# A change to a kernel

A Trainium2 kernel in raw Bass. Each change is traced through the code before it is run; then its result is given, and at the end why.

## The inputs

From the reference program:

~~~python
kernel_name = 'mk_xattn_ffn_d1_seqx_r4_7d3f17'
~~~

The reference program's inputs, by name, type and shape:

~~~text
x: float32 [2, 512, 1024]
ctx_4096: float32 [2, 1024, 1024]
L0_xattn_Wq: float32 [1024, 4096]
L0_xattn_Wk: float32 [1024, 1024]
L0_xattn_Wv: float32 [1024, 1024]
L0_xattn_Wo: float32 [4096, 1024]
L0_xattn_q_norm_w: float32 [128]
L0_xattn_k_norm_w: float32 [128]
L0_ffn_A: float32 [64, 16, 1024]
L0_ffn_B: float32 [64, 1024, 16]
L0_ffn_Wr: float32 [64, 1024]
~~~

## The kernel

This version passes the check below. Parts that the changes do not touch are left out, as marked.

~~~python
import concourse.bass as bass
from concourse import mybir
from contextlib import ExitStack
F32 = mybir.dt.float32
F32R = mybir.dt.float32r
ACT = mybir.ActivationFunctionType
ALU = mybir.AluOpType
AX = mybir.AxisListType
P = 128
NB = 2
SQ = 512
SC = 1024
SK = SC + SQ
D = 1024
DC = D // P
HEADS = 32
KVH = 8
DH = 128
GRP = HEADS // KVH
QT = SQ // P
KT = SK // P
CW = 512
HPC = CW // DH
LN_EPS = 1e-5
RMS_EPS = 1e-6
EXPERTS = 64
RANK = 16
KR = EXPERTS * RANK
GATE_SCALE = 32.0 / RANK
def split_matmul(nc, out, w_hi, w_lo, x_hi, x_lo, start, stop):
    nc.tensor.matmul(out, w_hi, x_hi, start=start, stop=False)
    nc.tensor.matmul(out, w_hi, x_lo, start=False, stop=False)
    return nc.tensor.matmul(out, w_lo, x_hi, start=False, stop=stop)
def projections(nc, x, ctx_t, w_kvq, q_norm, k_norm, ident, k_s, v_s, q_s):
    NKV = KVH // HPC
    NQC = HEADS // HPC
    CTX_PIECE = 256
    PIECE = DC * CTX_PIECE
    WROWS = PIECE // CW
    WP = DC // WROWS
    CP = SC // CTX_PIECE
    UNITS = 2 * NKV * KT + NQC * QT
    NORMS = NKV * KT + NQC * QT
    VUNITS = NKV * KT
    ITEMS = CP + WP * (2 * NKV + NQC)
    K_UNITS = NKV * KT
    LAST = UNITS - 1
    with ExitStack() as ctx:
        def sb(name, shape, dt=F32):
            return ctx.enter_context(nc.sbuf_tensor(name, shape, dt))
        def sem(name):
            return ctx.enter_context(nc.semaphore(name))
# ... lines 53 to 56 left out
        stage = sb("stage_a", [P, 2, PIECE])
# ... lines 58 to 68 left out
        ps_u = ctx.enter_context(nc.psum_tensor("ps_u", [P, 4, CW], F32))
        ps_t = ctx.enter_context(nc.psum_tensor("ps_t", [P, 2, CW], F32))
        ps_x = ctx.enter_context(nc.psum_tensor("ps_x", [P, 2, CW], F32))
        s_stage = [sem("a_stage0"), sem("a_stage1")]
        s_hi = sem("a_hi")
        s_lo = sem("a_lo")
# ... lines 75 to 95 left out
        s_xlo = sem("a_xlo")
# ... lines 97 to 100 left out
        W_READY = {0: 3, 1: CP + 2 * WP, 2: CP + 3 * WP, 3: CP + 4 * WP}
        C_READY = [2, 4, 5, 6]
        SHARED = 3
        def split_target(kind, ci, p):
            if kind == "w":
                rows = slice(p * WROWS, (p + 1) * WROWS)
                return w_hi[:, ci % 2, rows, :], w_lo[:, ci % 2, rows, :]
            cols = slice(p * CTX_PIECE, (p + 1) * CTX_PIECE)
            return kv_hi[:, :, cols], kv_lo[:, :, cols]
        @block.sync
        def _(sp):
            def load(item, free, src):
                sp.wait_ge(s_lo, free)
                sp.dma_start(stage[:, item % 2, :].rearrange("p (j n) -> p j n", j=src.shape[1]),
                             src).then_inc(s_stage[item % 2], 16)
# ... lines 116 to 144 left out
            def split(item, ready, done, free, hi, lo):
                raw = stage[:, item % 2, :].rearrange("p (j n) -> p j n", j=hi.shape[1])
                pool.wait_ge(s_stage[item % 2], ready)
                pool.wait_ge(s_unit, free)
                pool.sem_inc(s_carry, 1)
                nc.gpsimd.tensor_scalar(hi, raw, 1.0, 1.0, ALU.mult, ALU.mult).then_inc(s_hi, 1)
                pool.wait_ge(s_hi, done)
                nc.gpsimd.tensor_tensor(lo, raw, hi.bitcast(F32), ALU.subtract).then_inc(s_lo, 1)
# ... lines 153 to 176 left out
        def unit_plan():
            return ([("k", c, t) for c in range(NKV) for t in range(KT)]
                    + [("v", NKV + c, t) for c in range(NKV) for t in range(KT)])
        PLAN = unit_plan()
# ... lines 181 to 186 left out
            def product(u, wbuf, t, rest_ready=None):
                cols = slice(t * P, (t + 1) * P)
                for j in range(DC):
                    if rest_ready is not None and j == WROWS:
                        pe.wait_ge(s_lo, rest_ready)
                    last = split_matmul(nc, ps_u[:, u % 4, :], kv_hi[:, j, cols], kv_lo[:, j, cols],
                                        w_hi[:, wbuf, j, :], w_lo[:, wbuf, j, :], j == 0, j == DC - 1)
                last.then_inc(s_unit, 1)
            def transposes(m, ready, free):
                pe.wait_ge(s_kn, ready)
                pe.wait_ge(s_ev, free)
                for h in range(HPC):
                    last = nc.tensor.transpose(ps_t[:, m % 2, h * P:(h + 1) * P], kn[:, m % 2, h * P:(h + 1) * P],
                                               ident[:, :])
                last.then_inc(s_tr, 1)
# ... lines 202 to 258 left out
            def square(u, m, ready):
                act.wait_ge(s_unit, ready)
                nc.scalar.activation(sq[:, m % 2, :], ps_u[:, u % 4, :], ACT.Square).then_inc(s_sq, 1)
            def root(m, ready):
                act.wait_ge(s_var, ready)
                nc.scalar.activation(ss[:, m % 2, 1, :], ss[:, m % 2, 0, :], ACT.Sqrt).then_inc(s_sqrt, 1)
            def copy_out(m, ready, stored, weight):
                act.wait_ge(s_tr, ready)
                act.wait_ge(s_st[m % 2], stored)
                nc.scalar.activation(ev[:, m % 2, :], ps_t[:, m % 2, :], ACT.Copy, scale=weight).then_inc(s_ev, 1)
            def store(m, ready, dst):
                act.wait_ge(s_ev, ready)
                act.dma_start(dst, ev[:, m % 2, :].rearrange("d (h t) -> d h t", h=HPC)).then_inc(s_st[m % 2], 16)
# ... lines 272 to 304 left out
                    def out_block(r):
                        m = K_UNITS + r
                        copy_out(m, b * NORMS + j * (2 * QT) + (NORMS + m + 1),
                                 b * (8 * NORMS) + j * (16 * QT) + 16 * (m // 2 + 1), wqs[:, 0:1])
                        store(m, b * NORMS + j * (2 * QT) + (NORMS + m + 1),
                              q_s[bass.ds(j * (2 * HPC) + (r // QT) * HPC, HPC), bass.ds(b, 1), :,
                                  (r % QT) * P:(r % QT + 1) * P].rearrange("h o d t -> d (h o) t"))
# ... lines 312 to 327 left out
        def _(dve):
# ... lines 329 to 353 left out
            DV = 2 * NORMS + 4 * QT
# ... lines 355 to 390 left out
def attention(nc, k_s, v_s, q_s, wo, x, acc, ident):
    BLK = QT * (SK // CW)
    NBLK = SK // CW
    BODY = NB * GRP * BLK
    HB = NB * GRP
    TILES = HB * QT
    LAG_E, LAG_T, LAG_V = 3, BLK + 2, BLK + 4
    LAG_RB = BLK + 6
    LAG_O = LAG_V + BLK - 1
    RB = 4
    N_WO = QT * (D // CW)
    with ExitStack() as ctx:
        def sb(name, shape, dt=F32):
            return ctx.enter_context(nc.sbuf_tensor(name, shape, dt))
        def sem(name):
            return ctx.enter_context(nc.semaphore(name))
# ... lines 407 to 414 left out
        stage = sb("stage_b", [P, 2, SK])
# ... lines 416 to 418 left out
        o_hi = sb("o_hi", [P, GRP, SQ], F32R)
        o_lo = sb("o_lo", [P, GRP, SQ], F32R)
# ... lines 421 to 426 left out
        ps_s = ctx.enter_context(nc.psum_tensor("ps_s", [P, RB, CW], F32))
        ps_p = ctx.enter_context(nc.psum_tensor("ps_p", [P, 2, CW], F32))
        ps_o = ctx.enter_context(nc.psum_tensor("ps_o", [P, SQ], F32))
        ps_m = ctx.enter_context(nc.psum_tensor("ps_m", [P, CW], F32))
# ... lines 431 to 433 left out
        s_hi = sem("b_hi")
        s_lo = sem("b_lo")
# ... lines 436 to 447 left out
        s_o = sem("b_o")
# ... lines 449 to 451 left out
        s_add = sem("b_add")
        block = ctx.enter_context(nc.Block())
        ITEMS = [("k", 0), ("q", 0), ("q", 1), ("v", 0), ("k", 1), ("q", 2), ("v", 1), ("q", 3),
                 ("w", 0), ("w", 1), ("w", 2), ("w", 3), ("q", 4), ("q", 5), ("q", 6), ("q", 7)]
        NI = len(ITEMS)
        DONE = {it: i + 1 for i, it in enumerate(ITEMS)}
        assert NI % 2 == 0
        WO_SLOTS = {LAG_V + GRP * BLK + 4 + u + d: (b, u)
                    for b, d in ((0, 0), (1, GRP * BLK - BODY)) for u in range(N_WO)}
        WO_FIRST = [s for s, (b, u) in WO_SLOTS.items() if u == 0]
        WO_ALL = NB * N_WO
        SHARED = 3
        def split_operands(i):
            kind, n = ITEMS[i]
            if kind == "k":
                return k_hi[:, n, :], k_lo[:, n, :], stage[:, i % 2, :]
            if kind == "v":
                return (v_hi[:, n, :, :].rearrange("p t d -> p (t d)"), v_lo[:, n, :, :].rearrange("p t d -> p (t d)"),
                        stage[:, i % 2, :])
            if kind == "q":
                return q_hi[:, n % 2, :], q_lo[:, n % 2, :], stage[:, i % 2, 0:SQ]
            return wo_hi[:, n, :], wo_lo[:, n, :], stage[:, i % 2, 0:D]
        @block.sync
        def _(sp):
            with sp.Fori(0, KVH) as g:
                for i, (kind, n) in enumerate(ITEMS):
                    sp.wait_ge(s_lo, g * NI + (NI + i - 1))
                    if kind == "k":
                        dst, src = stage[:, i % 2, :], k_s[bass.ds(g, 1), n, :, :].rearrange("o d t -> d (o t)")
# ... lines 481 to 486 left out
                    else:
                        dst, src = stage[:, i % 2, 0:D], wo[bass.ds(g * (GRP * DH) + n * DH, DH), :]
                    sp.dma_start(dst, src).then_inc(s_stage[i % 2], 16)
        @block.gpsimd
        def _(pool):
            pool.sem_inc(s_lo, NI)
            def run(g):
                for i, (kind, n) in enumerate(ITEMS):
                    if isinstance(g, int) and i < SHARED:
                        continue
                    pool.wait_ge(s_stage[i % 2], g * (8 * NI) + 16 * (i // 2 + 1))
                    if kind == "k":
                        pool.wait_ge(s_score, g * BODY + (n + 1) * GRP * BLK)
                    elif kind == "v":
                        pool.wait_ge(s_pv, g * BODY + (n + 1) * GRP * BLK)
                    elif kind == "q":
                        pool.wait_ge(s_score, g * BODY + (BODY + (n - 1) * BLK))
                    else:
                        pool.wait_ge(s_wo, g * (NB * N_WO) + NB * N_WO)
                    hi, lo, raw = split_operands(i)
                    pool.sem_inc(s_carry, 1)
                    nc.gpsimd.tensor_scalar(hi, raw, 1.0, 1.0, ALU.mult, ALU.mult).then_inc(s_hi, 1)
                    pool.wait_ge(s_hi, g * NI + i + 1)
                    nc.gpsimd.tensor_tensor(lo, raw, hi.bitcast(F32), ALU.subtract).then_inc(s_lo, 1)
            pool.wait_ge(s_lo, NI + SHARED)
            run(0)
            with pool.Fori(1, KVH) as g:
                run(g)
        def exists(k, s):
            return not (isinstance(k, int) and (k == 0 and s < 0 or k == KVH and s >= 0))
        def wo_exists(k, s):
            return not (isinstance(k, int) and (k == 0 and WO_SLOTS[s][0] == 1 or k == KVH and WO_SLOTS[s][0] == 0))
        def slots(k):
            return range(BODY if not (isinstance(k, int) and k == KVH) else 2 * BLK + 8)
        @block.tensor
        def _(pe):
            pe.sem_inc(s_score, BODY)
            pe.sem_inc(s_pv, BODY)
            pe.sem_inc(s_wo, NB * N_WO)
            pe.sem_inc(s_tr, BODY)
            def run(k):
                for s in slots(k):
                    if exists(k, s):
                        n, i, c = s // BLK, (s % BLK) // NBLK, s % NBLK
                        if s % (GRP * BLK) == 0:
                            pe.wait_ge(s_lo, k * NI + (NI + DONE["k", n // GRP]))
                        if s % BLK == 0:
                            pe.wait_ge(s_lo, k * NI + (NI + DONE["q", n]))
                        pe.wait_ge(s_exp, k * BODY + (BODY + s - RB + 1))
                        qs, ks, b = slice(i * P, (i + 1) * P), slice(c * CW, (c + 1) * CW), n // GRP
# ... lines 537 to 539 left out
                    if exists(k, y):
                        n, j = y // BLK % HB, y % BLK
                        if y % (GRP * BLK) == 0:
                            pe.wait_ge(s_lo, k * NI + (NI + DONE["v", n // GRP]))
                        if j == 0:
                            pe.wait_ge(s_o, k * HB + (HB + y // BLK))
                        pe.wait_ge(s_plo, k * BODY + (BODY + y + 1))
                        split_matmul(nc, ps_o[:, :], v_hi[:, n // GRP, j, :], v_lo[:, n // GRP, j, :],
                                     pt_hi[:, j % 2, :], pt_lo[:, j % 2, :], j == 0, j == BLK - 1).then_inc(s_pv, 1)
                    y = s - LAG_T
                    if exists(k, y):
# ... lines 551 to 554 left out
                        for i in range(QT):
                            last = nc.tensor.transpose(ps_p[:, j % 2, i * P:(i + 1) * P],
                                                       pr[:, n % 2, i, j * P:(j + 1) * P], ident[:, :])
                        last.then_inc(s_tr, 1)
                    y = s - LAG_RB
                    if y % BLK == 0 and exists(k, y):
                        n = y // BLK % HB
                        before = -N_WO if s < WO_FIRST[1] else 0 if s < WO_FIRST[0] else N_WO
                        pe.wait_ge(s_ri, k * HB + (y // BLK + 1))
                        pe.wait_ge(s_on, k * HB + (HB + y // BLK))
                        pe.wait_ge(s_add, k * WO_ALL + (WO_ALL + before))
                        for i in range(QT):
                            last = nc.tensor.transpose(ps_m[:, i * P:(i + 1) * P],
                                                       ri[:, n % 2, i:i + 1].to_broadcast([P, P]), ident[:, :])
                        last.then_inc(s_rb, 1)
                    if s in WO_SLOTS and wo_exists(k, s):
                        b, u = WO_SLOTS[s]
                        before = u - b * N_WO
                        if u == 0:
                            y = (s - LAG_RB) // BLK
                            if not exists(k, y):
                                y = -1
                            pe.wait_ge(s_on, k * HB + (HB + y + 1))
                            pe.wait_ge(s_olo, k * HB + (HB + (GRP if b == 0 else 0)))
                            if b == 0:
                                pe.wait_ge(s_lo, k * NI + (NI + DONE["w", GRP - 1]))
                        else:
                            pe.wait_ge(s_add, k * WO_ALL + (WO_ALL + before))
                        qs, ws = slice(u // 2 * P, (u // 2 + 1) * P), slice(u % 2 * CW, (u % 2 + 1) * CW)
                        for h in range(GRP):
                            last = split_matmul(nc, ps_m[:, :], o_hi[:, h, qs], o_lo[:, h, qs],
                                                wo_hi[:, h, ws], wo_lo[:, h, ws], h == 0, h == GRP - 1)
                        last.then_inc(s_wo, 1)
            run(0)
            with pe.Fori(1, KVH) as k:
                run(k)
            run(KVH)
        @block.scalar
        def _(act):
            act.sem_inc(s_exp, BODY)
            act.sem_inc(s_on, HB)
            for i in range(SHARED):
                hi, lo, raw = split_operands(i)
                act.wait_ge(s_stage[i % 2], 16 * (i // 2 + 1))
                nc.scalar.activation(hi, raw, ACT.Copy).then_inc(s_hi, 1)
            def run(k):
                for s in slots(k):
                    if isinstance(k, int) and k == 0 and s == 2 * BLK:
                        act.dma_start(acc[:, :, :], x.rearrange("(t p) d -> p t d", p=P)).then_inc(s_acc, 16)
                    y = s - LAG_E
                    if exists(k, y):
                        n, i, c = y // BLK % HB, (y % BLK) // NBLK, y % NBLK
                        if y % BLK == 0:
                            pr_free = k * BODY + (BODY + (y // BLK - 1) * BLK)
                            act.wait_ge(s_tr, pr_free)
                        act.wait_ge(s_nm, k * TILES + (y // NBLK + 1))
                        nc.scalar.activation(pr[:, n % 2, i, c * CW:(c + 1) * CW], ps_s[:, y % RB, :], ACT.Exp,
                                             bias=nm[:, n % 2, i:i + 1],
                                             accum_out=rs[:, n % 2, i, c:c + 1]).then_inc(s_exp, 1)
                    y = s - LAG_O - 1
                    if y % BLK == 0 and exists(k, y):
                        h = y // BLK % GRP
                        if h == 0:
                            act.wait_ge(s_wo, k * WO_ALL + (WO_ALL + y // BLK // GRP * N_WO))
                        act.wait_ge(s_o, k * HB + (HB + y // BLK + 1))
                        nc.scalar.activation(o_hi[:, h, :], on[:, :], ACT.Copy).then_inc(s_ohi, 1)
                    y = s - LAG_RB - 1
                    if y % BLK == 0 and exists(k, y):
                        act.wait_ge(s_olo, k * HB + (HB + y // BLK))
                        act.wait_ge(s_rb, k * HB + (y // BLK + 1))
                        nc.scalar.activation(on[:, :], ps_m[:, :], ACT.Copy).then_inc(s_on, 1)
                    y = s - LAG_T
                    if exists(k, y):
                        j = y % BLK
                        act.wait_ge(s_pv, k * BODY + (BODY + y - 1))
                        act.wait_ge(s_tr, k * BODY + (BODY + y + 1))
                        nc.scalar.activation(pt_hi[:, j % 2, :], ps_p[:, j % 2, :], ACT.Copy).then_inc(s_phi, 1)
            run(0)
            with act.Fori(1, KVH) as k:
# ... lines 634 to 636 left out
        def _(dve):
# ... lines 638 to 641 left out
            for i in range(SHARED):
                hi, lo, raw = split_operands(i)
                dve.wait_ge(s_hi, i + 1)
                nc.vector.tensor_tensor(lo, raw, hi.bitcast(F32), ALU.subtract).then_inc(s_lo, 1)
            def run(k):
                for s in slots(k):
                    y = s - LAG_O
                    if y % BLK == 0 and exists(k, y):
                        dve.wait_ge(s_pv, k * BODY + (BODY + y + BLK))
                        dve.wait_ge(s_on, k * HB + (HB + y // BLK + 1))
                        nc.vector.tensor_tensor(on[:, :], ps_o[:, :], on[:, :], ALU.mult).then_inc(s_o, 1)
                    if exists(k, s):
                        n, i, c = s // BLK, (s % BLK) // NBLK, s % NBLK
                        dve.wait_ge(s_score, k * BODY + (BODY + s + 1))
                        nc.vector.reduce_max(mx[:, n % 2, i, c:c + 1], ps_s[:, s % RB, :], AX.X).then_inc(s_max, 1)
                        if c == NBLK - 1:
                            dve.wait_ge(s_max, k * BODY + s + 1)
                            nc.vector.tensor_reduce(nm[:, n % 2, i:i + 1], mx[:, n % 2, i, :], AX.X, ALU.max,
                                                    negate=True).then_inc(s_nm, 1)
                    y = s - LAG_T
                    if exists(k, y):
                        j = y % BLK
                        dve.wait_ge(s_phi, k * BODY + (y + 1))
                        nc.vector.tensor_tensor(pt_lo[:, j % 2, :], ps_p[:, j % 2, :], pt_hi[:, j % 2, :].bitcast(F32),
                                                ALU.subtract).then_inc(s_plo, 1)
                    y = s - LAG_RB + 2
                    if y % BLK == 0 and exists(k, y):
                        n = y // BLK % HB
                        dve.wait_ge(s_exp, k * BODY + (BODY + y + BLK))
                        nc.vector.tensor_reduce(rt[:, n % 2, :], rs[:, n % 2, :, :], AX.X, ALU.add).then_inc(s_rt, 1)
                    y = s - LAG_RB + 1
                    if y % BLK == 0 and exists(k, y):
                        n = y // BLK % HB
                        dve.wait_ge(s_rt, k * HB + (y // BLK + 1))
                        nc.vector.reciprocal(ri[:, n % 2, :], rt[:, n % 2, :]).then_inc(s_ri, 1)
                    y = s - LAG_O - 2
                    if y % BLK == 0 and exists(k, y):
                        h = y // BLK % GRP
                        dve.wait_ge(s_ohi, k * HB + (y // BLK + 1))
                        nc.vector.tensor_tensor(o_lo[:, h, :], on[:, :], o_hi[:, h, :].bitcast(F32),
                                                ALU.subtract).then_inc(s_olo, 1)
                    if s in WO_SLOTS and wo_exists(k, s):
                        b, u = WO_SLOTS[s]
                        if isinstance(k, int) and k == 0 and u == 0:
                            dve.wait_ge(s_acc, 16)
                        dve.wait_ge(s_wo, k * WO_ALL + (WO_ALL + u - b * N_WO + 1))
                        part = acc[:, b * QT + u // 2, u % 2 * CW:(u % 2 + 1) * CW]
                        nc.vector.tensor_tensor(part, part, ps_m[:, :], ALU.add).then_inc(s_add, 1)
            run(0)
            with dve.Fori(1, KVH) as k:
                run(k)
            run(KVH)
def experts(nc, a_t, b_r, wr_t, acc, ident, out):
    TOP = 8
    TAKEN = -3.0e38
    MC = KR // P
    RC = P // EXPERTS
    NE = D // CW
    NV = QT * NE
    with ExitStack() as ctx:
        def sb(name, shape, dt=F32):
            return ctx.enter_context(nc.sbuf_tensor(name, shape, dt))
        def sem(name):
            return ctx.enter_context(nc.semaphore(name))
        y_hi = sb("y_hi", [P, DC, SQ], F32R)
        y_lo = sb("y_lo", [P, DC, SQ], F32R)
        h_hi = sb("h_hi", [P, MC, SQ], F32R)
        h_lo = sb("h_lo", [P, MC, SQ], F32R)
        b_hi = sb("b_hi", [P, MC, D], F32R)
        b_lo = sb("b_lo", [P, MC, D], F32R)
        a_hi = sb("a_hi", [P, 2, DC, P], F32R)
        a_lo = sb("a_lo", [P, 2, DC, P], F32R)
        wr_hi = sb("wr_hi", [P, DC, EXPERTS], F32R)
        wr_lo = sb("wr_lo", [P, DC, EXPERTS], F32R)
        stage = sb("stage_c", [P, 2, D])
        yn = sb("yn", [P, 2, D])
        gx = sb("gx", [P, SQ])
        hg = sb("hg", [P, 2, SQ])
        gates = sb("gates", [P, QT, P])
        ln_st = sb("ln_st_c", [P, NE, 6])
        ln_mv = sb("ln_mv_c", [P, 2])
        ln_r = sb("ln_r_c", [P, 2])
        sc = sb("sc", [P, EXPERTS])
        sc2 = sb("sc2", [P, EXPERTS])
        z = sb("z", [P, 2, EXPERTS])
        best = sb("best", [P, 2, TOP])
        row = sb("row", [P, 3])
        ps_x = ctx.enter_context(nc.psum_tensor("ps_xc", [P, NE, CW], F32))
        ps_h = ctx.enter_context(nc.psum_tensor("ps_h", [P, 2, SQ], F32))
        ps_y = ctx.enter_context(nc.psum_tensor("ps_y", [P, 2, CW], F32))
        ps_g = ctx.enter_context(nc.psum_tensor("ps_g", [P, SQ], F32))
        ps_r = ctx.enter_context(nc.psum_tensor("ps_r", [P, EXPERTS], F32))
        s_stage = [sem("c_stage0"), sem("c_stage1")]
        s_hi = sem("c_hi")
        s_bhi = sem("c_bhi")
        s_lo = sem("c_lo")
        s_dv = sem("c_dv")
        s_var = sem("c_var")
        s_root = sem("c_root")
        s_yn = sem("c_yn")
        s_xtr = sem("c_xtr")
        s_xhi = sem("c_xhi")
        s_xlo = sem("c_xlo")
        s_r = sem("c_r")
        s_sc = sem("c_sc")
        s_rmax = sem("c_rmax")
        s_e = sem("c_e")
        s_gate = sem("c_gate")
        s_h = sem("c_h")
        s_g = sem("c_g")
        s_gx = sem("c_gx")
        s_hg = sem("c_hg")
        s_hhi = sem("c_hhi")
        s_hlo = sem("c_hlo")
# ... lines 756 to 759 left out
        ITEMS = [("r", 0, 0), ("a", 0, 0)]
        for m in range(MC):
            if m + 1 < MC:
                ITEMS.append(("a", 0, m + 1))
            ITEMS.append(("b", 0, m))
        ITEMS += [("a", 1, m) for m in range(MC)]
        AT = {it: i for i, it in enumerate(ITEMS)}
        def landed(eng, i):
            eng.wait_ge(s_stage[i % 2], 16 * (i // 2 + 1))
        LN_STEPS = ["n0", "n1", "t0", "n2", "t1", "n3", "t2", "t3", "r0", "r1", "r2", "r3"]
        STEPS = [(s[0], 0, int(s[1])) for s in LN_STEPS]
        STEPS += [("h", 0, m) for m in range(MC + 1)]
        between = [["n0"], ["n1", "t0"], ["n2", "t1"], ["n3", "t2"], ["t3", "r0"], ["r1"], ["r2"], ["r3"]]
        for v in range(NV):
            STEPS += [("y", 0, v)] + [(s[0], 1, int(s[1])) for s in between[v]]
        STEPS += [("h", 1, m) for m in range(MC + 1)] + [("y", 1, v) for v in range(NV)]
        @block.sync
        def _(sp):
            a_view = a_t.rearrange("(j p) n -> p j n", p=P)
            for i, (kind, b, m) in enumerate(ITEMS):
                if i >= 2:
                    sp.wait_ge(s_lo, i - 1)
                if kind == "r":
                    dst = stage[:, i % 2, 0:DC * EXPERTS].rearrange("p (j n) -> p j n", j=DC)
                    src = wr_t.rearrange("(j p) n -> p j n", p=P)
                elif kind == "a":
                    dst = stage[:, i % 2, :].rearrange("p (j n) -> p j n", j=DC)
                    src = a_view[:, :, m * P:(m + 1) * P]
                else:
                    dst, src = stage[:, i % 2, :], b_r[m * P:(m + 1) * P, :]
                sp.dma_start(dst, src).then_inc(s_stage[i % 2], 16)
        @block.gpsimd
        def _(pool):
            n_hi = 0
            for i, (kind, b, m) in enumerate(ITEMS):
                raw = stage[:, i % 2, :]
                if kind == "b":
                    pool.wait_ge(s_bhi, m + 1)
                    nc.gpsimd.tensor_tensor(b_lo[:, m, :], raw, b_hi[:, m, :].bitcast(F32), ALU.subtract)\
                        .then_inc(s_lo, 1)
                    continue
                landed(pool, i)
                if kind == "r":
                    hi, lo, raw = wr_hi[:, :, :], wr_lo[:, :, :], stage[:, i % 2, 0:DC * EXPERTS]
                else:
                    hi, lo = a_hi[:, m % 2, :, :], a_lo[:, m % 2, :, :]
                    if b * MC + m >= 2:
                        pool.wait_ge(s_h, b * MC + m - 1)
                hi, lo = hi.rearrange("p j n -> p (j n)"), lo.rearrange("p j n -> p (j n)")
                nc.gpsimd.tensor_scalar(hi, raw, 1.0, 1.0, ALU.mult, ALU.mult).then_inc(s_hi, 1)
                n_hi += 1
                pool.wait_ge(s_hi, n_hi)
                nc.gpsimd.tensor_tensor(lo, raw, hi.bitcast(F32), ALU.subtract).then_inc(s_lo, 1)
        @block.tensor
        def _(pe):
            for kind, b, n in STEPS:
                if kind == "t":
                    t = b * QT + n
                    pe.wait_ge(s_yn, t + 1)
                    for e in range(NE):
                        if t:
                            pe.wait_ge(s_xlo, NE * (t - 1) + e + 1)
                        for j in range(HPC):
                            c = e * HPC + j
                            last = nc.tensor.transpose(ps_x[:, e, j * P:(j + 1) * P],
                                                       yn[:, t % 2, c * P:(c + 1) * P], ident[:, :])
                        last.then_inc(s_xtr, 1)
                elif kind == "r":
                    t = b * QT + n
                    if t == 0:
                        pe.wait_ge(s_lo, AT["r", 0, 0] + 1)
                    else:
                        pe.wait_ge(s_sc, t)
                    pe.wait_ge(s_xlo, NE * (t + 1))
                    cols = slice(n * P, (n + 1) * P)
                    for j in range(DC):
                        last = split_matmul(nc, ps_r[:, :], y_hi[:, j, cols], y_lo[:, j, cols],
                                            wr_hi[:, j, :], wr_lo[:, j, :], j == 0, j == DC - 1)
                    last.then_inc(s_r, 1)
                elif kind == "h":
                    if n < MC:
                        q = b * MC + n
                        pe.wait_ge(s_lo, AT["a", b, n] + 1)
                        if q >= 2:
                            pe.wait_ge(s_hg, q - 1)
                        for j in range(DC):
                            last = split_matmul(nc, ps_h[:, n % 2, :], a_hi[:, n % 2, j, :], a_lo[:, n % 2, j, :],
                                                y_hi[:, j, :], y_lo[:, j, :], j == 0, j == DC - 1)
                        last.then_inc(s_h, 1)
                    if n == 0:
                        pe.wait_ge(s_gate, RC * QT * (b + 1))
                        if b:
                            pe.wait_ge(s_gx, b)
                        for i in range(QT):
                            last = nc.tensor.transpose(ps_g[:, i * P:(i + 1) * P], gates[:, i, :], ident[:, :])
                        last.then_inc(s_g, 1)
                elif kind == "y":
                    q = b * NV + n
                    i, e = n // NE, n % NE
                    if n == 0:
                        pe.wait_ge(s_hlo, MC * (b + 1))
                        if b == 0:
                            pe.wait_ge(s_lo, AT["b", 0, MC - 1] + 1)
                    if q >= 2:
                        pe.wait_ge(s_ot, q - 1)
                    rows, cols = slice(i * P, (i + 1) * P), slice(e * CW, (e + 1) * CW)
                    for m in range(MC):
                        last = split_matmul(nc, ps_y[:, n % 2, :], h_hi[:, m, rows], h_lo[:, m, rows],
                                            b_hi[:, m, cols], b_lo[:, m, cols], m == 0, m == MC - 1)
                    last.then_inc(s_y, 1)
        @block.scalar
        def _(act):
            for kind, b, n in STEPS:
                t = b * QT + n
# ... lines 874 to 876 left out
                elif kind == "t":
                    if b == 1 and n == 0:
                        act.wait_ge(s_h, MC)
                    for e in range(NE):
                        act.wait_ge(s_xtr, NE * t + e + 1)
                        nc.scalar.activation(y_hi[:, e * HPC:(e + 1) * HPC, n * P:(n + 1) * P],
                                             ps_x[:, e, :].rearrange("p (j t) -> p j t", j=HPC), ACT.Copy)\
                            .then_inc(s_xhi, 1)
                elif kind == "r":
                    act.wait_ge(s_rmax, t + 1)
                    nc.scalar.activation(z[:, 1, :], sc[:, :], ACT.Exp, bias=row[:, 0:1]).then_inc(s_e, 1)
                elif kind == "h":
                    if n > 0:
                        m = n - 1
                        q = b * MC + m
                        if m == 0:
                            act.wait_ge(s_g, b + 1)
                            if b:
                                act.wait_ge(s_hg, MC)
                            nc.scalar.activation(gx[:, :], ps_g[:, :], ACT.Copy).then_inc(s_gx, 1)
                        if b == 1 and m == 0:
                            act.wait_ge(s_y, NV)
                        act.wait_ge(s_hg, q + 1)
                        nc.scalar.activation(h_hi[:, m, :], hg[:, m % 2, :], ACT.Copy).then_inc(s_hhi, 1)
                        if b == 0:
                            landed(act, AT["b", 0, m])
                            nc.scalar.activation(b_hi[:, m, :], stage[:, AT["b", 0, m] % 2, :], ACT.Copy)\
                                .then_inc(s_bhi, 1)
                elif kind == "y":
                    q = b * NV + n
                    act.wait_ge(s_ot, q + 1)
                    act.dma_start(out[(b * QT + n // NE) * P:(b * QT + n // NE + 1) * P,
                                      n % NE * CW:(n % NE + 1) * CW],
                                  acc[:, b * QT + n // NE, n % NE * CW:(n % NE + 1) * CW]).then_inc(s_out, 16)
            act.wait_ge(s_out, 16 * NB * NV)
        @block.vector
        def _(dve):
            links = [0]
            def link(ins):
                links[0] += 1
                ins.then_inc(s_dv, 1)
                dve.wait_ge(s_dv, links[0])
            for kind, b, n in STEPS:
                t = b * QT + n
                if kind == "n":
# ... lines 922 to 925 left out
                    link(nc.vector.bn_aggr(ln_mv[:, :], ln_st[:, :, :]))
                    nc.vector.tensor_scalar(ln_mv[:, 1:2], ln_mv[:, 1:2], LN_EPS, None, ALU.add).then_inc(s_var, 1)
                    dve.wait_ge(s_root, t + 1)
                    link(nc.vector.reciprocal(ln_r[:, 1:2], ln_r[:, 0:1]))
                    if t >= 2:
                        dve.wait_ge(s_xtr, NE * (t - 1))
                    nc.vector.tensor_scalar(yn[:, t % 2, :], acc[:, t, :], ln_mv[:, 0:1], ln_r[:, 1:2],
                                            ALU.subtract, ALU.mult).then_inc(s_yn, 1)
                    dve.wait_ge(s_yn, t + 1)
                elif kind == "t":
                    for e in range(NE):
                        dve.wait_ge(s_xhi, NE * t + e + 1)
                        rows, cols = slice(e * HPC, (e + 1) * HPC), slice(n * P, (n + 1) * P)
                        nc.vector.tensor_tensor(y_lo[:, rows, cols], ps_x[:, e, :].rearrange("p (j t) -> p j t", j=HPC),
                                                y_hi[:, rows, cols].bitcast(F32), ALU.subtract).then_inc(s_xlo, 1)
                elif kind == "r":
                    dve.wait_ge(s_r, t + 1)
                    nc.vector.tensor_copy(sc[:, :], ps_r[:, :]).then_inc(s_sc, 1)
                    dve.wait_ge(s_sc, t + 1)
                    link(nc.vector.max(best[:, 0, :], sc[:, :]))
                    nc.vector.tensor_scalar(row[:, 0:1], best[:, 0, 0:1], -1.0, None, ALU.mult).then_inc(s_rmax, 1)
                    link(nc.vector.match_replace(z[:, 0, :], best[:, 0, :], sc[:, :], TAKEN))
                    link(nc.vector.max(best[:, 1, :], z[:, 0, :]))
                    link(nc.vector.match_replace(sc2[:, :], best[:, 1, :], z[:, 0, :], TAKEN))
                    link(nc.vector.tensor_scalar(z[:, 0, :], sc2[:, :], TAKEN, None, ALU.is_equal))
                    dve.wait_ge(s_e, t + 1)
                    link(nc.vector.tensor_tensor(z[:, 1, :], z[:, 1, :], z[:, 0, :], ALU.mult))
                    link(nc.vector.reduce_sum(row[:, 1:2], z[:, 1, :], AX.X))
                    link(nc.vector.reciprocal(row[:, 2:3], row[:, 1:2]))
                    if b == 1 and n == 0:
                        dve.wait_ge(s_g, 1)
                    for r in range(RC):
                        nc.vector.tensor_scalar(gates[:, n, r * EXPERTS:(r + 1) * EXPERTS], z[:, 1, :], row[:, 2:3],
                                                GATE_SCALE, ALU.mult, ALU.mult).then_inc(s_gate, 1)
                    dve.wait_ge(s_gate, RC * (t + 1))
                elif kind == "h":
                    if n > 0:
                        m = n - 1
                        q = b * MC + m
                        dve.wait_ge(s_h, q + 1)
                        dve.wait_ge(s_gx, b + 1)
                        if q >= 2:
                            dve.wait_ge(s_hlo, q - 1)
                        nc.vector.tensor_tensor(hg[:, m % 2, :], ps_h[:, m % 2, :], gx[:, :], ALU.mult)\
                            .then_inc(s_hg, 1)
                        dve.wait_ge(s_hhi, q + 1)
                        nc.vector.tensor_tensor(h_lo[:, m, :], hg[:, m % 2, :], h_hi[:, m, :].bitcast(F32),
                                                ALU.subtract).then_inc(s_hlo, 1)
                elif kind == "y":
                    q = b * NV + n
                    dve.wait_ge(s_y, q + 1)
                    part = acc[:, b * QT + n // NE, n % NE * CW:(n % NE + 1) * CW]
                    nc.vector.tensor_tensor(part, part, ps_y[:, n % 2, :], ALU.add).then_inc(s_ot, 1)
def cross_attention_and_experts(nc, x, ctx_t, w_kvq, q_norm, k_norm, wo, a_t, b_r, wr_t, out):
    x_rows = x.rearrange("b s d -> (b s) d")
    out_rows = out.rearrange("b s d -> (b s) d")
    k_s = nc.dram_tensor("k_s", (KVH, NB, P, SK), F32, kind="Internal").ap()
    v_s = nc.dram_tensor("v_s", (KVH, NB, P, KT, DH), F32, kind="Internal").ap()
    q_s = nc.dram_tensor("q_s", (HEADS, NB, P, SQ), F32, kind="Internal").ap()
    with nc.sbuf_tensor("ident", [P, P], F32) as ident:
        projections(nc, x_rows, ctx_t, w_kvq, q_norm, k_norm, ident, k_s, v_s, q_s)
        with nc.sbuf_tensor("acc", [P, NB * QT, D], F32) as acc:
            attention(nc, k_s, v_s, q_s, wo, x_rows, acc, ident)
            experts(nc, a_t, b_r, wr_t, acc, ident, out_rows)
def kernel(**inputs):
# ... lines 991 to 1006 left out
    ins = [nc.dram_tensor(n, a.shape, F32, kind="ExternalInput").ap() for n, a in arrays.items()]
    out = nc.dram_tensor("out_0", (NB, SQ, D), F32, kind="ExternalOutput").ap()
# ... lines 1009 to 1012 left out
~~~

## The check

Each version is built for the chip and then run in the instruction-level simulator with its race detector on. The run must end, and the outputs must be finite and agree with the reference within bounds. A version can fail by a data race, a semaphore race, a deadlock, NaN or inf, wrong values, a read of memory that it has not written, or a refusal by the build. The simulator fills memory that was never written with NaN and refuses most reads of bytes that still belong to an earlier tile.

## Change 1, to the kernel above

~~~diff
--- before.py
+++ after.py
@@ -516,6 +516,10 @@
             return not (isinstance(k, int) and (k == 0 and s < 0 or k == KVH and s >= 0))
         def wo_exists(k, s):
             return not (isinstance(k, int) and (k == 0 and WO_SLOTS[s][0] == 1 or k == KVH and WO_SLOTS[s][0] == 0))
+        def last_units(k):
+            return isinstance(k, int) and k == KVH
+        def wo_bank(k, u):
+            return ps_o[:, :] if last_units(k) and u % 2 else ps_m[:, :]
         def slots(k):
             return range(BODY if not (isinstance(k, int) and k == KVH) else 2 * BLK + 8)
         @block.tensor
@@ -578,11 +582,13 @@
                             pe.wait_ge(s_olo, k * HB + (HB + (GRP if b == 0 else 0)))
                             if b == 0:
                                 pe.wait_ge(s_lo, k * NI + (NI + DONE["w", GRP - 1]))
+                        elif last_units(k) and u == 1:
+                            pe.wait_ge(s_o, k * HB + HB)
                         else:
-                            pe.wait_ge(s_add, k * WO_ALL + (WO_ALL + before))
+                            pe.wait_ge(s_add, k * WO_ALL + (WO_ALL + before - (1 if last_units(k) else 0)))
                         qs, ws = slice(u // 2 * P, (u // 2 + 1) * P), slice(u % 2 * CW, (u % 2 + 1) * CW)
                         for h in range(GRP):
-                            last = split_matmul(nc, ps_m[:, :], o_hi[:, h, qs], o_lo[:, h, qs],
+                            last = split_matmul(nc, wo_bank(k, u), o_hi[:, h, qs], o_lo[:, h, qs],
                                                 wo_hi[:, h, ws], wo_lo[:, h, ws], h == 0, h == GRP - 1)
                         last.then_inc(s_wo, 1)
             run(0)
@@ -686,7 +692,7 @@
                             dve.wait_ge(s_acc, 16)
                         dve.wait_ge(s_wo, k * WO_ALL + (WO_ALL + u - b * N_WO + 1))
                         part = acc[:, b * QT + u // 2, u % 2 * CW:(u % 2 + 1) * CW]
-                        nc.vector.tensor_tensor(part, part, ps_m[:, :], ALU.add).then_inc(s_add, 1)
+                        nc.vector.tensor_tensor(part, part, wo_bank(k, u), ALU.add).then_inc(s_add, 1)
             run(0)
             with dve.Fori(1, KVH) as k:
                 run(k)
@@ -721,20 +727,19 @@
         ln_st = sb("ln_st_c", [P, NE, 6])
         ln_mv = sb("ln_mv_c", [P, 2])
         ln_r = sb("ln_r_c", [P, 2])
-        sc = sb("sc", [P, EXPERTS])
-        sc2 = sb("sc2", [P, EXPERTS])
-        z = sb("z", [P, 2, EXPERTS])
-        best = sb("best", [P, 2, TOP])
-        row = sb("row", [P, 3])
+        z = sb("z", [P, 2, QT, EXPERTS])
+        best = sb("best", [P, QT, 2, TOP])
+        row = sb("row", [P, 4, QT])
         ps_x = ctx.enter_context(nc.psum_tensor("ps_xc", [P, NE, CW], F32))
         ps_h = ctx.enter_context(nc.psum_tensor("ps_h", [P, 2, SQ], F32))
         ps_y = ctx.enter_context(nc.psum_tensor("ps_y", [P, 2, CW], F32))
         ps_g = ctx.enter_context(nc.psum_tensor("ps_g", [P, SQ], F32))
-        ps_r = ctx.enter_context(nc.psum_tensor("ps_r", [P, EXPERTS], F32))
+        ps_r = ctx.enter_context(nc.psum_tensor("ps_r", [P, QT, EXPERTS], F32))
         s_stage = [sem("c_stage0"), sem("c_stage1")]
         s_hi = sem("c_hi")
         s_bhi = sem("c_bhi")
         s_lo = sem("c_lo")
+        s_blo = sem("c_blo")
         s_dv = sem("c_dv")
         s_var = sem("c_var")
         s_root = sem("c_root")
@@ -744,6 +749,7 @@
         s_xlo = sem("c_xlo")
         s_r = sem("c_r")
         s_sc = sem("c_sc")
+        s_rtr = sem("c_rtr")
         s_rmax = sem("c_rmax")
         s_e = sem("c_e")
         s_gate = sem("c_gate")
@@ -764,12 +770,16 @@
             ITEMS.append(("b", 0, m))
         ITEMS += [("a", 1, m) for m in range(MC)]
         AT = {it: i for i, it in enumerate(ITEMS)}
+        def splits(i):
+            return sum((kind == "b") == (ITEMS[i][0] == "b") for kind, _, _ in ITEMS[:i + 1])
+        def split_sem(i):
+            return s_blo if ITEMS[i][0] == "b" else s_lo
         def landed(eng, i):
             eng.wait_ge(s_stage[i % 2], 16 * (i // 2 + 1))
-        LN_STEPS = ["n0", "n1", "t0", "n2", "t1", "n3", "t2", "t3", "r0", "r1", "r2", "r3"]
+        LN_STEPS = ["n0", "n1", "t0", "n2", "t1", "n3", "t2", "t3", "r0", "s0"]
         STEPS = [(s[0], 0, int(s[1])) for s in LN_STEPS]
         STEPS += [("h", 0, m) for m in range(MC + 1)]
-        between = [["n0"], ["n1", "t0"], ["n2", "t1"], ["n3", "t2"], ["t3", "r0"], ["r1"], ["r2"], ["r3"]]
+        between = [["n0"], ["n1", "t0"], ["n2", "t1"], ["n3", "t2"], ["t3", "r0"], ["s0"], [], []]
         for v in range(NV):
             STEPS += [("y", 0, v)] + [(s[0], 1, int(s[1])) for s in between[v]]
         STEPS += [("h", 1, m) for m in range(MC + 1)] + [("y", 1, v) for v in range(NV)]
@@ -778,7 +788,7 @@
             a_view = a_t.rearrange("(j p) n -> p j n", p=P)
             for i, (kind, b, m) in enumerate(ITEMS):
                 if i >= 2:
-                    sp.wait_ge(s_lo, i - 1)
+                    sp.wait_ge(split_sem(i - 2), splits(i - 2))
                 if kind == "r":
                     dst = stage[:, i % 2, 0:DC * EXPERTS].rearrange("p (j n) -> p j n", j=DC)
                     src = wr_t.rearrange("(j p) n -> p j n", p=P)
@@ -794,9 +804,6 @@
             for i, (kind, b, m) in enumerate(ITEMS):
                 raw = stage[:, i % 2, :]
                 if kind == "b":
-                    pool.wait_ge(s_bhi, m + 1)
-                    nc.gpsimd.tensor_tensor(b_lo[:, m, :], raw, b_hi[:, m, :].bitcast(F32), ALU.subtract)\
-                        .then_inc(s_lo, 1)
                     continue
                 landed(pool, i)
                 if kind == "r":
@@ -825,45 +832,50 @@
                                                        yn[:, t % 2, c * P:(c + 1) * P], ident[:, :])
                         last.then_inc(s_xtr, 1)
                 elif kind == "r":
-                    t = b * QT + n
-                    if t == 0:
-                        pe.wait_ge(s_lo, AT["r", 0, 0] + 1)
-                    else:
-                        pe.wait_ge(s_sc, t)
-                    pe.wait_ge(s_xlo, NE * (t + 1))
-                    cols = slice(n * P, (n + 1) * P)
+                    if b == 0:
+                        pe.wait_ge(s_lo, splits(AT["r", 0, 0]))
+                    pe.wait_ge(s_xlo, NE * QT * (b + 1))
+                    if b:
+                        pe.wait_ge(s_gx, b)
                     for j in range(DC):
-                        last = split_matmul(nc, ps_r[:, :], y_hi[:, j, cols], y_lo[:, j, cols],
-                                            wr_hi[:, j, :], wr_lo[:, j, :], j == 0, j == DC - 1)
+                        last = split_matmul(nc, ps_g[0:EXPERTS, :], wr_hi[:, j, :], wr_lo[:, j, :],
+                                            y_hi[:, j, :], y_lo[:, j, :], j == 0, j == DC - 1)
                     last.then_inc(s_r, 1)
+                elif kind == "s":
+                    pe.wait_ge(s_sc, b + 1)
+                    if b:
+                        pe.wait_ge(s_gate, RC * b)
+                    for i in range(QT):
+                        last = nc.tensor.transpose(ps_r[:, i, :], gx[0:EXPERTS, i * P:(i + 1) * P],
+                                                   ident[0:EXPERTS, 0:EXPERTS])
+                    last.then_inc(s_rtr, 1)
                 elif kind == "h":
-                    if n < MC:
-                        q = b * MC + n
-                        pe.wait_ge(s_lo, AT["a", b, n] + 1)
-                        if q >= 2:
-                            pe.wait_ge(s_hg, q - 1)
-                        for j in range(DC):
-                            last = split_matmul(nc, ps_h[:, n % 2, :], a_hi[:, n % 2, j, :], a_lo[:, n % 2, j, :],
-                                                y_hi[:, j, :], y_lo[:, j, :], j == 0, j == DC - 1)
-                        last.then_inc(s_h, 1)
-                    if n == 0:
-                        pe.wait_ge(s_gate, RC * QT * (b + 1))
-                        if b:
-                            pe.wait_ge(s_gx, b)
-                        for i in range(QT):
-                            last = nc.tensor.transpose(ps_g[:, i * P:(i + 1) * P], gates[:, i, :], ident[:, :])
-                        last.then_inc(s_g, 1)
+                    if n == MC:
+                        continue
+                    q = b * MC + n
+                    pe.wait_ge(s_lo, splits(AT["a", b, n]))
+                    if q >= 2:
+                        pe.wait_ge(s_hg, q - 1)
+                    for j in range(DC):
+                        if n == 1 and j == DC - 2:
+                            pe.wait_ge(s_gate, RC * (b + 1))
+                            for i in range(QT):
+                                last = nc.tensor.transpose(ps_g[:, i * P:(i + 1) * P], gates[:, i, :], ident[:, :])
+                            last.then_inc(s_g, 1)
+                        last = split_matmul(nc, ps_h[:, n % 2, :], a_hi[:, n % 2, j, :], a_lo[:, n % 2, j, :],
+                                            y_hi[:, j, :], y_lo[:, j, :], j == 0, j == DC - 1)
+                    last.then_inc(s_h, 1)
                 elif kind == "y":
                     q = b * NV + n
                     i, e = n // NE, n % NE
-                    if n == 0:
-                        pe.wait_ge(s_hlo, MC * (b + 1))
-                        if b == 0:
-                            pe.wait_ge(s_lo, AT["b", 0, MC - 1] + 1)
                     if q >= 2:
                         pe.wait_ge(s_ot, q - 1)
                     rows, cols = slice(i * P, (i + 1) * P), slice(e * CW, (e + 1) * CW)
                     for m in range(MC):
+                        if n == 0:
+                            pe.wait_ge(s_hlo, MC * b + m + 1)
+                            if b == 0:
+                                pe.wait_ge(s_blo, m + 1)
                         last = split_matmul(nc, ps_y[:, n % 2, :], h_hi[:, m, rows], h_lo[:, m, rows],
                                             b_hi[:, m, cols], b_lo[:, m, cols], m == 0, m == MC - 1)
                     last.then_inc(s_y, 1)
@@ -883,8 +895,15 @@
                                              ps_x[:, e, :].rearrange("p (j t) -> p j t", j=HPC), ACT.Copy)\
                             .then_inc(s_xhi, 1)
                 elif kind == "r":
-                    act.wait_ge(s_rmax, t + 1)
-                    nc.scalar.activation(z[:, 1, :], sc[:, :], ACT.Exp, bias=row[:, 0:1]).then_inc(s_e, 1)
+                    act.wait_ge(s_r, b + 1)
+                    if b:
+                        act.wait_ge(s_hg, MC * b)
+                    nc.scalar.activation(gx[0:EXPERTS, :], ps_g[0:EXPERTS, :], ACT.Copy).then_inc(s_sc, 1)
+                elif kind == "s":
+                    act.wait_ge(s_rmax, b + 1)
+                    for i in range(QT):
+                        nc.scalar.activation(z[:, 1, i, :], ps_r[:, i, :], ACT.Exp, bias=row[:, 0, i:i + 1])\
+                            .then_inc(s_e, 1)
                 elif kind == "h":
                     if n > 0:
                         m = n - 1
@@ -938,26 +957,34 @@
                         rows, cols = slice(e * HPC, (e + 1) * HPC), slice(n * P, (n + 1) * P)
                         nc.vector.tensor_tensor(y_lo[:, rows, cols], ps_x[:, e, :].rearrange("p (j t) -> p j t", j=HPC),
                                                 y_hi[:, rows, cols].bitcast(F32), ALU.subtract).then_inc(s_xlo, 1)
-                elif kind == "r":
-                    dve.wait_ge(s_r, t + 1)
-                    nc.vector.tensor_copy(sc[:, :], ps_r[:, :]).then_inc(s_sc, 1)
-                    dve.wait_ge(s_sc, t + 1)
-                    link(nc.vector.max(best[:, 0, :], sc[:, :]))
-                    nc.vector.tensor_scalar(row[:, 0:1], best[:, 0, 0:1], -1.0, None, ALU.mult).then_inc(s_rmax, 1)
-                    link(nc.vector.match_replace(z[:, 0, :], best[:, 0, :], sc[:, :], TAKEN))
-                    link(nc.vector.max(best[:, 1, :], z[:, 0, :]))
-                    link(nc.vector.match_replace(sc2[:, :], best[:, 1, :], z[:, 0, :], TAKEN))
-                    link(nc.vector.tensor_scalar(z[:, 0, :], sc2[:, :], TAKEN, None, ALU.is_equal))
-                    dve.wait_ge(s_e, t + 1)
-                    link(nc.vector.tensor_tensor(z[:, 1, :], z[:, 1, :], z[:, 0, :], ALU.mult))
-                    link(nc.vector.reduce_sum(row[:, 1:2], z[:, 1, :], AX.X))
-                    link(nc.vector.reciprocal(row[:, 2:3], row[:, 1:2]))
-                    if b == 1 and n == 0:
-                        dve.wait_ge(s_g, 1)
+                elif kind == "s":
+                    second = gates[:, :, 0:EXPERTS]
+                    dve.wait_ge(s_rtr, b + 1)
+                    for i in range(QT):
+                        ins = nc.vector.max(best[:, i, 0, :], ps_r[:, i, :])
+                    link(ins)
+                    nc.vector.tensor_scalar(row[:, 0, :], best[:, :, 0, 0], -1.0, None, ALU.mult).then_inc(s_rmax, 1)
+                    for i in range(QT):
+                        ins = nc.vector.match_replace(z[:, 0, i, :], best[:, i, 0, :], ps_r[:, i, :], TAKEN)
+                    link(ins)
+                    for i in range(QT):
+                        ins = nc.vector.max(best[:, i, 1, :], z[:, 0, i, :])
+                    link(ins)
+                    if b:
+                        dve.wait_ge(s_g, b)
+                    for i in range(QT):
+                        ins = nc.vector.match_replace(second[:, i, :], best[:, i, 1, :], z[:, 0, i, :], TAKEN)
+                    link(ins)
+                    link(nc.vector.tensor_scalar(z[:, 0, :, :], second, TAKEN, None, ALU.is_equal))
+                    dve.wait_ge(s_e, QT * (b + 1))
+                    link(nc.vector.tensor_tensor(z[:, 1, :, :], z[:, 1, :, :], z[:, 0, :, :], ALU.mult))
+                    link(nc.vector.tensor_reduce(row[:, 1, :], z[:, 1, :, :], AX.X, ALU.add))
+                    link(nc.vector.reciprocal(row[:, 2, :], row[:, 1, :]))
+                    link(nc.vector.tensor_scalar(row[:, 3, :], row[:, 2, :], GATE_SCALE, None, ALU.mult))
                     for r in range(RC):
-                        nc.vector.tensor_scalar(gates[:, n, r * EXPERTS:(r + 1) * EXPERTS], z[:, 1, :], row[:, 2:3],
-                                                GATE_SCALE, ALU.mult, ALU.mult).then_inc(s_gate, 1)
-                    dve.wait_ge(s_gate, RC * (t + 1))
+                        nc.vector.tensor_tensor(gates[:, :, r * EXPERTS:(r + 1) * EXPERTS], z[:, 1, :, :],
+                                                row[:, 3, :].rearrange("p (t a) -> p t a", a=1)
+                                                .to_broadcast([P, QT, EXPERTS]), ALU.mult).then_inc(s_gate, 1)
                 elif kind == "h":
                     if n > 0:
                         m = n - 1
@@ -971,6 +998,10 @@
                         dve.wait_ge(s_hhi, q + 1)
                         nc.vector.tensor_tensor(h_lo[:, m, :], hg[:, m % 2, :], h_hi[:, m, :].bitcast(F32),
                                                 ALU.subtract).then_inc(s_hlo, 1)
+                        if b == 0:
+                            dve.wait_ge(s_bhi, m + 1)
+                            nc.vector.tensor_tensor(b_lo[:, m, :], stage[:, AT["b", 0, m] % 2, :],
+                                                    b_hi[:, m, :].bitcast(F32), ALU.subtract).then_inc(s_blo, 1)
                 elif kind == "y":
                     q = b * NV + n
                     dve.wait_ge(s_y, q + 1)
~~~

### Trace

**Step 1. Hunks in order.**
- `wo_bank`, `last_units`: odd `wo` units at `k == KVH` use `ps_o`.
- PE `wo` waits: `s_o` for u=1, `s_add` lowered by one at `k == KVH`; matmul target `wo_bank`.
- DVE `acc` add reads `wo_bank`.
- `sc`, `sc2` removed; `z`, `best`, `row`, `ps_r` gain a `QT` dim.
- New semaphores `s_blo`, `s_rtr`.
- `splits`, `split_sem`; STEPS get one "r" and one "s" per batch.
- SP waits on `split_sem(i - 2)`.
- Pool's `b_lo` subtract removed.
- PE "r" writes `ps_g[0:64]`; "s" transposes `gx` into `ps_r`; gate transposes move into "h" n=1; "y" waits per m.
- ACT "r" copies `ps_g` to `gx`; ACT "s" runs Exp on `ps_r`.
- DVE "s" reads `ps_r` directly; DVE "h" writes `b_lo`.

**Step 2. `wo_bank` at k=8.** QT=4, BLK=12, BODY=96, HB=8, N_WO=8, WO_ALL=16, LAG_V=16, LAG_O=27. For b=1, d=48-96=-48, so slots are 16+48+4-48+u = 20..27; only b=1 exists at k=8. Is `ps_o` free at u=1 (s=21)? The last PV matmul is y=-1 at s=15. The last reader is `tensor_tensor(on, ps_o, on)` at y=-12, s=15. The PV wait `s_o >= k*HB + (HB + y // BLK)` is the count before head y//BLK; for the head after -1 it is `k*HB + HB` = 72, the new wait. The seed of `s_o` lies in left-out lines. That read is complete before u=1 writes.

**Step 3. `s_add` lowered.** `before` = u-8. The old value 144+u-8 means the adds of units 0..u-1 are done; the new value covers 0..u-2. At u=2: 137, unit 0 added, and unit 0 was the last user of `ps_m`. At u=7: 142, units 0..5, and unit 5 last used `ps_o`. DVE reads unit u-1 from the other tensor, each 512 fp32, one bank. DVE's `s_wo` wait is unchanged. The u=0 waits are untouched and u=1 follows them on PE. This hunk holds.

**Step 4. PSUM space and operands.** `ps_x` 2 banks, `ps_h` 2, `ps_y` 2, `ps_g` 1, `ps_r` 4×64×4 = 1024 bytes, 1 bank: 8 banks. The "r" matmul has stationary [128,64], moving [128,512], output [64,512], one bank. The transpose takes `gx[0:64, 128 cols]` with `ident[0:64, 0:64]` and gives [128,64] fp32. `match_replace` has one PSUM input. SBUF growth is about 1.5 KiB.

**Step 5. Split counts and deadlock.** ITEMS: r(0), a0(1), a1(2), b0(3), a2(4), b1(5), …, a7(14), b6(15), b7(16), a(1,0..7) at 17..24. `splits`: r→1, a0→2, a1→3, a(1,0)→10, b_m→m+1, matching Pool's `s_lo` and DVE's `s_blo` increments. Item 5 waits `s_blo >= 1`: DVE h1 needs `s_bhi >= 1` (item 3 landed, which needs `s_lo >= 2`), `s_h >= 1` and `s_gx >= 1`. Item 16 waits a7 split, item 17 waits `s_blo >= 7`, item 18 waits `s_blo >= 8`; the `s_blo` counts come from batch 0 "h" steps, and the a7 split is made by Pool after `s_h >= 6`, also from batch 0 "h" steps. Can the moved gate transposes block? PE h1 waits `s_gate >= 2`, which DVE "s" gives without needing h1. ACT h1 waits `s_g >= 1`, given inside PE h1, then `s_hg >= 1`. No cycle. DVE's read of `stage` is ordered through `s_bhi`, which follows `landed(act, …)`, and the slot is refilled only after `s_blo`.

**Step 6. `ps_g` and `gx`.** PE "r" writes, `s_r`, ACT copies to `gx[0:64]`, `s_sc`, PE "s" reads. The gate transposes overwrite `ps_g` after `s_gate`, which follows `s_rtr`, which follows `s_sc`. ACT's full `gx` write waits `s_g`, incremented by a PE instruction later than the "s" transposes; the Trainium skill, "PSUM — Partial Sum Buffer", states matmuls complete in program order. For b=1, PE "r" waits `s_gx >= 1` and ACT waits `s_hg >= 8`. The transposes inside the open `ps_h` group write another bank, so its written bits are undisturbed.

**Step 7. `gates`, `second`, "y".** `second` is written by `match_replace`, linked, read by `is_equal`, linked, then overwritten. For b=1 `dve.wait_ge(s_g, 1)` precedes it. `s_gate` rises by RC=2 per batch, matching `RC * (b + 1)` and `RC * b`. The removed self-wait on `s_gate` guarded `z` and `row`; in batch 1 DVE has since waited on `s_gx`, which descends from `s_gate >= 2`. PE y0 waits `s_hlo >= 8b+m+1` and, for b=0, `s_blo >= m+1` before each m; later units follow m=7.

**Step 8. `ps_r` read by two engines.** Before the change only DVE read `ps_r`, copying it to SBUF `sc`. Now, for b=0:
- DVE: `wait_ge(s_rtr, 1)`, four `max(best[:, i, 0, :], ps_r[:, i, :])`, link, then `tensor_scalar(row[:, 0, :], …).then_inc(s_rmax, 1)`.
- DVE next, with no wait: four `match_replace(z[:, 0, i, :], best[:, i, 0, :], ps_r[:, i, :], TAKEN)`.
- ACT: `wait_ge(s_rmax, 1)`, then four `activation(z[:, 1, i, :], ps_r[:, i, :], ACT.Exp, …)`.

Does anything order ACT's four reads against DVE's four `match_replace` reads? ACT is released by `s_rmax`, which is incremented before them. DVE's `wait_ge(s_e, 4)` comes four links after them. `link` uses `s_dv`, on which ACT never waits. All four slices, bytes 0..1023, sit in one 2 KiB bank on all 128 partitions, so every quadrant is shared, and i=0 against i=0 is the same bytes. The Trainium skill, "PSUM — Partial Sum Buffer", states that two engines on one bank and quadrant collide, ScalarE read with VectorE read included, whether columns overlap or not, and that colliding readers mostly get wrong data. No wait orders the one stream against the other, so they are unordered on every schedule, for b=0 and again for b=1. This is a PSUM bank conflict.

**Step 9. Remaining `ps_r` accesses.** PE's write for b=1 waits `s_gate >= 2`, which follows `s_e >= 4` and the linked DVE reads. ACT's first read follows the transposes through `s_rtr` and `s_rmax`, and follows the `max` reads through the link. `z[:, 0]` and `z[:, 1]` are disjoint SBUF bytes. Those are ordered.

**Step 10. Weighing.** Attention, counts, shapes and initial writes close. One fault stands: ACT's Exp and DVE's `match_replace` read the `ps_r` bank with no semaphore between them, first at step "s0" of batch 0, before any output store. The Trainium skill does not say whether the simulator's detector reports a read against a read; the check lists bank conflicts among data races. The forecast is a data race by PSUM bank conflict on `ps_r`.

Verdict before the run: it fails with a data race (chance of passing: 22 in 100).

### Result

The version failed with a data race.

~~~text
PsumBankConflict: PSUM bank conflict (core 0): Activation READ(ps_r) and the earlier DVE READ(ps_r) both use PSUM bank 7, partitions 0-31, and nothing orders them: the earlier instruction is DVE instruction #2735 and engine Activation is only synchronized with DVE instructions through #2731.
Prior Instruction I-12648 : DVE MatchReplace out=[dt.float32@z_set+192:[[512, 128], [1, 64]]] in=[dt.float32@best_set+48:[[64, 128], [1, 8]], dt.float32@ps_r_set+192:[[256, 128], [1, 64]]] imm_value=-3e+38  update:S[c_dv]++1
Current Instruction I-12450 : ACT Activation wait:S[c_rmax]>=1 out=[dt.float32@z_set+256:[[512, 128], [1, 64]]] in=[dt.float32@ps_r_set:[[256, 128], [1, 64]], dt.float32@row_set:[[16, 128], [1, 1]], 1, 0] func=ActivationFunctionType.Exp  update:S[c_e]++1
Prior Instruction Traceback:
  File
~~~

## Trying a fix

Step 8 found it. The message's ACT Activation is Exp for `i=0`, released at `c_rmax` 1. DVE instruction #2735 is the `i=3` MatchReplace, beyond #2731, ACT's last synchronized DVE instruction. Both read `ps_r` in bank 7. The traceback is cut after "File".

~~~diff
--- before.py
+++ after.py
@@ -964,8 +964,8 @@
                         ins = nc.vector.max(best[:, i, 0, :], ps_r[:, i, :])
                     link(ins)
-                    nc.vector.tensor_scalar(row[:, 0, :], best[:, :, 0, 0], -1.0, None, ALU.mult).then_inc(s_rmax, 1)
                     for i in range(QT):
                         ins = nc.vector.match_replace(z[:, 0, i, :], best[:, i, 0, :], ps_r[:, i, :], TAKEN)
                     link(ins)
+                    nc.vector.tensor_scalar(row[:, 0, :], best[:, :, 0, 0], -1.0, None, ALU.mult).then_inc(s_rmax, 1)
                     for i in range(QT):
                         ins = nc.vector.max(best[:, i, 1, :], z[:, 0, i, :])
~~~

The `s_rmax` increment now follows the link after DVE's last `ps_r` read in each batch, so Exp starts with the bank quiet. The next DVE work reads `z` and `best` in SBUF. No count or space changes, and `match_replace` needs neither `row` nor `s_e`, so no cycle arises. The remaining risk is a second fault that the early stop hid in the rewritten expert steps, which the other trace steps make unlikely. Chance of passing: 85 in 100.

The patched version passed the check.

The pass confirms the forecast: the conflict on `ps_r` is gone, and none that it hid shows. The patched version was not run on a chip. The patch cures the fault: the last `match_replace` read of `ps_r` now comes before the release through `s_rmax`. It gives up only the overlap of Exp with those reads and keeps the rest of the change. No hunk was tested alone.

## Why change 1 failed

The rule comes from the Trainium skill, "PSUM — Partial Sum Buffer": two engines on one bank × quadrant collide, reads against reads and disjoint columns included. By that page a chip is harmed when the reads overlap: error status 1004 and mostly wrong data. In the original kernel Exp and `match_replace` both read `sc`, an SBUF copy, so only DVE read `ps_r`.

The trace in hindsight. The forecast was right, and step 8 decided it.

Step 4's "growth is about 1.5 KiB" is wrong: `z` +1536, `best` +192, `row` +52, `sc` and `sc2` −512, net 1268 bytes per partition. The verdict did not depend on it.

Step 10's "the check lists bank conflicts among data races" is false: the check as printed names a data race and does not mention banks. The message settles step 10's doubt: the detector reports a read against a read.

Steps 2 and 3 rested on left-out lines (the seeds of `s_o` and `s_add`, the PV step's `y`). The patched version keeps that code, and its pass clears it in the simulator only. The trace named no second fault, and none showed.

To carry over. When a change drops a PSUM-to-SBUF copy so that ScalarE and VectorE both read the PSUM tensor, check that semaphores order every read of one engine against every read of the other in that bank × quadrant. Pay most attention to the reads issued after the increment that releases the second engine.
